# A change to a kernel

A Trainium2 kernel in Tile. Each change is traced through the code before it is run; then its result is given, and at the end why.

## The reference

~~~python
import numpy as np
import jax
import jax.numpy as jnp
def _softmax(x, axis=-1):
    return jax.nn.softmax(x, axis=axis)
def _gelu(x):
    return jax.nn.gelu(x, approximate=True)
def _silu(x):
    return jax.nn.silu(x)
def _sigmoid(x):
    return jax.nn.sigmoid(x)
def _layernorm(x, axis=-1, eps=1e-05):
    m = jnp.mean(x, axis=axis, keepdims=True)
    v = jnp.var(x, axis=axis, keepdims=True)
    return (x - m) / jnp.sqrt(v + eps)
def _scatter_add(tgt, idx, src, axis=0):
    return tgt.at[idx].add(src)
def _segment_sum(src, seg, n):
    return jax.ops.segment_sum(src, seg, n)
kernel_name = 'mk_seq_preln_d1_jaxref_r4_332231'
def setup_inputs(seed: int=0):
    np.random.seed(seed)
    _w = jnp.asarray
    def _L0_attn_setup():
        import jax, jax.numpy as jnp
        import numpy as np
        B, S, QD = (2, 1024, 512)
        H, D = (32, 64)
        INNER = H * D
        key = jax.random.key(seed)
        ks = jax.random.split(key, 6)
        scale = 1.0 / np.sqrt(QD)
        return {'hidden_states': jax.random.normal(ks[0], (B, S, QD), dtype=jnp.float32), 'Wq': jax.random.normal(ks[1], (QD, INNER), dtype=jnp.float32) * scale, 'Wk': jax.random.normal(ks[2], (QD, INNER), dtype=jnp.float32) * scale, 'Wv': jax.random.normal(ks[3], (QD, INNER), dtype=jnp.float32) * scale, 'Wo': jax.random.normal(ks[4], (INNER, QD), dtype=jnp.float32) * (1.0 / np.sqrt(INNER)), 'bo': jax.random.normal(ks[5], (QD,), dtype=jnp.float32) * 0.01}
    _L0_attn_in = _L0_attn_setup()
    def _L0_ffn_setup():
        import jax, jax.numpy as jnp
        import numpy as np
        E, TOP_K, D, H = (8, 2, 512, 352)
        B, S = (2, 512)
        key = jax.random.key(seed)
        ks = jax.random.split(key, 8)
        x = jax.random.normal(ks[0], (B, S, D), dtype=jnp.float32)
        gate_w = jax.random.normal(ks[1], (E, D), dtype=jnp.float32) * (1.0 / np.sqrt(D))
        gate_b = jax.random.normal(ks[2], (E,), dtype=jnp.float32) * 0.01
        bias = jnp.zeros((E,), dtype=jnp.float32)
        w1 = jax.random.normal(ks[3], (E, H, D), dtype=jnp.float32) * (1.0 / np.sqrt(D))
        b1 = jax.random.normal(ks[4], (E, H), dtype=jnp.float32) * 0.01
        w2 = jax.random.normal(ks[5], (E, D, H), dtype=jnp.float32) * (1.0 / np.sqrt(H))
        b2 = jax.random.normal(ks[6], (E, D), dtype=jnp.float32) * 0.01
        return {'x': x, 'gate_w': gate_w, 'gate_b': gate_b, 'bias': bias, 'w1': w1, 'b1': b1, 'w2': w2, 'b2': b2}
    _L0_ffn_in = _L0_ffn_setup()
    _d = {'L0_attn_hidden_states': _L0_attn_in['hidden_states'], 'L0_attn_Wq': _L0_attn_in['Wq'], 'L0_attn_Wk': _L0_attn_in['Wk'], 'L0_attn_Wv': _L0_attn_in['Wv'], 'L0_attn_Wo': _L0_attn_in['Wo'], 'L0_attn_bo': _L0_attn_in['bo'], 'L0_ffn_gate_w': _L0_ffn_in['gate_w'], 'L0_ffn_gate_b': _L0_ffn_in['gate_b'], 'L0_ffn_bias': _L0_ffn_in['bias'], 'L0_ffn_w1': _L0_ffn_in['w1'], 'L0_ffn_b1': _L0_ffn_in['b1'], 'L0_ffn_w2': _L0_ffn_in['w2'], 'L0_ffn_b2': _L0_ffn_in['b2']}
    _x0 = _d['L0_attn_hidden_states']
    _d['L0_attn_hidden_states'] = jax.random.normal(jax.random.fold_in(jax.random.key(seed), 1), (1, 2048, 512), dtype=_x0.dtype)
    del _x0
    return _d
def reference(L0_attn_hidden_states, L0_attn_Wq, L0_attn_Wk, L0_attn_Wv, L0_attn_Wo, L0_attn_bo, L0_ffn_gate_w, L0_ffn_gate_b, L0_ffn_bias, L0_ffn_w1, L0_ffn_b1, L0_ffn_w2, L0_ffn_b2):
    def _L0_attn_ref(hidden_states, Wq, Wk, Wv, Wo, bo):
        import jax, jax.numpy as jnp
        import numpy as np
        B, S, QD = (2, 1024, 512)
        H, D = (32, 64)
        INNER = H * D
        b, s, _ = hidden_states.shape
        def proj(W):
            return (hidden_states @ W).reshape(b, s, H, D).transpose(0, 2, 1, 3)
        q = jax.nn.relu(proj(Wq))
        k = jax.nn.relu(proj(Wk))
        v = proj(Wv)
        kv = jnp.einsum('bhsd,bhse->bhde', k, v)
        qkv = jnp.einsum('bhsd,bhde->bhse', q, kv)
        key_sum = k.sum(axis=2)
        normalizer = jnp.einsum('bhsd,bhd->bhs', q, key_sum)
        normalizer = jnp.clip(normalizer, 1e-06, None)[..., None]
        out = qkv / normalizer
        out = out.transpose(0, 2, 1, 3).reshape(b, s, INNER)
        return out @ Wo + bo
    def _L0_ffn_ref(x, gate_w, gate_b, bias, w1, b1, w2, b2):
        import jax, jax.numpy as jnp
        import numpy as np
        E, TOP_K, D, H = (8, 2, 512, 352)
        B, S = (2, 512)
        b, s, d = x.shape
        xf = x.reshape(-1, d)
        scores = xf @ gate_w.T + gate_b + bias
        top_scores, top_idx = jax.lax.top_k(scores, TOP_K)
        gates = jax.nn.softmax(top_scores, axis=-1)
        comb = jnp.sum(jax.nn.one_hot(top_idx, E, dtype=gates.dtype) * gates[..., None], axis=1)
        h = jax.nn.silu(jnp.einsum('td,ehd->teh', xf, w1) + b1)
        y = jnp.einsum('teh,edh->ted', h, w2) + b2
        out = jnp.einsum('ted,te->td', y, comb)
        return out.reshape(b, s, d)
    x = L0_attn_hidden_states
    x = x + _L0_attn_ref(_layernorm(x, axis=-1), L0_attn_Wq, L0_attn_Wk, L0_attn_Wv, L0_attn_Wo, L0_attn_bo)
    x = x + _L0_ffn_ref(_layernorm(x, axis=-1), L0_ffn_gate_w, L0_ffn_gate_b, L0_ffn_bias, L0_ffn_w1, L0_ffn_b1, L0_ffn_w2, L0_ffn_b2)
    return x
_drawn_inputs = setup_inputs
def setup_inputs(seed=0):
    import zlib
    import numpy as np
    out = dict(_drawn_inputs(seed))
    spreads = {'L0_ffn_bias': (0.0, 0.1)}
    factors = {'L0_ffn_b1': 8.0, 'L0_ffn_b2': 8.0}
    for name, (base, spread) in spreads.items():
        noise = np.random.default_rng([zlib.crc32(name.encode()), seed]).standard_normal(out[name].shape)
        drawn = base * np.exp(spread * noise) if base else spread * noise
        out[name] = jnp.asarray(drawn.astype(out[name].dtype))
    for name, factor in factors.items():
        out[name] = (out[name] * factor).astype(out[name].dtype)
    return out
~~~

## The kernel

This version passes the check below.

~~~python
from contextlib import ExitStack
from itertools import chain, repeat
import concourse.bass as bass
import concourse.tile as tile
from concourse import mybir
from concourse.bass import ds, ts
from concourse.masks import make_identity
from concourse._compat import with_exitstack
FP = mybir.dt.float32
FR = mybir.dt.float32r
BF = mybir.dt.bfloat16
I32 = mybir.dt.int32
U32 = mybir.dt.uint32
AF = mybir.ActivationFunctionType
ALU = mybir.AluOpType
AX = mybir.AxisListType
PSUM = bass.MemoryType.PSUM
DRAM = bass.MemoryType.DRAM
P = 128
N_TRASH = 2048 + 15 * P
@with_exitstack
def linear_attention__then__moe_kernel(
    ctx: ExitStack,
    tc: tile.TileContext,
    x: bass.AP,
    wq: bass.AP,
    wk: bass.AP,
    wv: bass.AP,
    wo: bass.AP,
    bo: bass.AP,
    gate_w: bass.AP,
    gate_b: bass.AP,
    bias: bass.AP,
    w1: bass.AP,
    b1: bass.AP,
    w2: bass.AP,
    b2: bass.AP,
    out: bass.AP,
):
    nc = tc.nc
    S, C = x.shape
    INNER = wq.shape[1]
    E, HF = b1.shape
    D = 64
    CC = C // P
    NT = S // P
    TB = 512
    TT = TB // P
    QW = 512
    NQ = INNER // QW
    PP = QW // P
    HQ = QW // D
    NH = -(-HF // P)
    HL = HF - (NH - 1) * P
    NTT = 2 * NT + E - 1
    J = NT
    EPS = 1e-5
    F1B = 2
    WARM = 10
    G1 = 9
    F1 = -(-(2 * G1 * P - E * (P - 1)) // P) // 2 * 2
    assert E * J == P and E * NT == P
    SB = NT + 1
    NB = E * SB
    SPARE = NTT - 2 * NT
    CX = C + 3
    NE = NTT - 2
    H1 = 16
    YB = 4
    const = ctx.enter_context(tc.tile_pool(name="const", bufs=1))
    fp1 = ctx.enter_context(tc.tile_pool(name="fp1", bufs=1))
    dram = ctx.enter_context(tc.tile_pool(name="dram", bufs=1, space=DRAM))
    ps = ctx.enter_context(tc.tile_pool(name="ps", bufs=2, space=PSUM))
    KB = 256
    W1N = E * CC * HF
    W2N = E * NH * C
    AREA = 2 * W1N + W2N
    area = const.tile([P, AREA], FR, name="area")
    def region(kb, n):
        return area[:, kb * KB : kb * KB + n]
    xT = [
        region(k0, 16 * KB).rearrange("p (l c s) -> p l c s", l=2, c=CC) for k0 in (0, 16, 32, 88)
    ]
    slot_s = [
        region(k0, 16 * KB).rearrange("p (c l n) -> p c l n", c=CC, l=2) for k0 in (48, 104)
    ]
    slot_n = [
        region(k0, 16 * KB).rearrange("p (c l n) -> p c l n", c=CC, l=2) for k0 in (64, 120)
    ]
    kvt = region(80, 4 * KB).rearrange("p (l a b) -> p l a b", l=2, a=PP)
    stage = region(84, 4 * KB).rearrange("p (l n) -> p l n", l=2)
    wos = [region(k0, 4 * KB).rearrange("p (l n) -> p l n", l=2) for k0 in (80, 84)]
    w1a = [
        area[:, l * W1N : (l + 1) * W1N].rearrange("p (e c h) -> p e c h", e=E, c=CC)
        for l in range(2)
    ]
    w1f = [area[:, l * W1N : (l + 1) * W1N] for l in range(2)]
    w2h = area[:, 2 * W1N :].rearrange("p (e k n) -> p e k n", e=E, k=NH)
    xnd = dram.tile([NT, P, 2, C], FR, name="xnd")
    kvd = dram.tile([NQ, P, 2, PP, P], FR, name="kvd")
    x1d = dram.tile([NT, P, C], FP, name="x1d")
    w1d = dram.tile([2, P, W1N], FR, name="w1d")
    NZ = E + SPARE
    assert N_TRASH == S + NZ * P
    xs_d = dram.tile([(NB + NZ) * P, CX], FP, name="xs_d")
    xs_b = xs_d.rearrange("(b p) c -> b p c", p=P)
    hd = dram.tile([NTT, P, HF], FP, name="hd")
    E2 = 3
    w2d = dram.tile([E2, HF + 1, C], FR, name="w2d")
    def acc_bank(name):
        return ps.tile([P, 512], FP, tag="acc", bufs=4, name=name)
    def mm_bank(name):
        return ps.tile([P, 512], FP, tag="mm", bufs=2, name=name)
    def aux_bank(name):
        return ps.tile([P, 512], FP, tag="aux", bufs=2, name=name)
    def mm3(o, lhs, rhs, start, stop):
        (lh, ll), (rh, rl) = lhs, rhs
        first = nc.tensor.matmul(o, lh, rh, start=start, stop=False)
        nc.tensor.matmul(o, lh, rl, start=False, stop=False)
        nc.tensor.matmul(o, ll, rh, start=False, stop=stop)
        return first
    def split(hi, lo, src, on=nc.vector):
        return nc.scalar.copy(hi, src), on.tensor_sub(lo, src, hi.bitcast(FP))
    def hold(held, behind):
        after = mybir.DependencyInfo(mybir.DependencyClass.Sync, mybir.DependencyReason.SCHED_ONLY)
        for ins in held:
            tc.add_manual_dep(ins.ins, behind.ins.name, after, reason="order")
    def words(engine, o, i):
        engine.dma_start(o.bitcast(FP), i.bitcast(FP))
    ident = const.tile([P, P], FP, name="ident")
    make_identity(nc, ident)
    eps = const.tile([P, 1], FP, name="eps")
    nc.vector.memset(eps, EPS)
    nc.scalar.activation(const.tile([P, 16], FP, tag="sm", bufs=3, name="sm")[:, 0:1], eps, AF.Sqrt)
    HB = 3
    hbuf = fp1.tile([P, HB, NH * P], FP, name="hbuf")
    rc = ctx.enter_context(tc.tile_pool(name="rc", bufs=1))
    frp = ctx.enter_context(tc.tile_pool(name="frp", bufs=1))
    rawp = tc.tile_pool(name="rawp", bufs=1, side="right")
    rows = ExitStack()
    rawp = rows.enter_context(rawp)
    attn = ExitStack()
    fpb = attn.enter_context(tc.tile_pool(name="fpb", bufs=1))
    frw = attn.enter_context(tc.tile_pool(name="frw", bufs=1))
    xs = {}
    def load_x(t):
        xs[t] = fpb.tile([P, C], FP, tag="x", bufs=3, name="xt")
        nc.sync.dma_start(xs[t], x[ts(t, P), :])
    raws = {}
    def raw_load(key, src):
        raws[key] = rawp.tile([P, CX], FP, tag="raw", bufs=4, name="raw")[:, 0:512]
        return nc.sync.dma_start(raws[key], src)
    def raw_split(key, hi, lo, on=nc.vector):
        return split(hi, lo, raws.pop(key), on)
    load_x(0)
    for c in range(CC):
        raw_load(("k", 0, c), wk[ts(c, P), ts(0, QW)])
    load_x(1)
    def norm(xt, dst):
        sm = const.tile([P, 16], FP, tag="sm", bufs=3, name="sm")
        st, mv, sd, rs = sm[:, 0:6], sm[:, 6:8], sm[:, 8:9], sm[:, 9:10]
        first = nc.vector.bn_stats(st, xt)
        nc.vector.bn_aggr(mv, st)
        root = nc.scalar.activation(sd, mv[:, 1:2], AF.Sqrt, bias=eps)
        nc.vector.reciprocal(rs, sd)
        last = nc.vector.tensor_scalar(dst, xt, mv[:, 0:1], rs, ALU.subtract, ALU.mult)
        return first, root, last
    def norm_sums(xt, more):
        sm = const.tile([P, 16], FP, tag="sm", bufs=3, name="sm")
        total, nm = (sm[:, n : n + 1] for n in range(2))
        nc.vector.scalar_tensor_tensor(xt, more, 1.0, xt, ALU.mult, ALU.add, accum_out=total)
        nc.vector.tensor_scalar_mul(nm, total, -1.0 / C)
        return sm
    def norm_end(xt, sm, dst):
        nm, ss, sd, rs, nr = (sm[:, n : n + 1] for n in range(1, 6))
        nc.scalar.activation(dst, xt, AF.Square, bias=nm, accum_out=ss)
        nc.scalar.activation(sd, ss, AF.Sqrt, bias=eps, scale=1.0 / C)
        nc.vector.reciprocal(rs, sd)
        nc.vector.tensor_mul(nr, nm, rs)
        nc.scalar.activation(dst, xt, AF.Identity, bias=nr, scale=rs)
    def transpose4(src, name):
        tp = aux_bank(name)
        tp3 = tp.rearrange("p (c s) -> p c s", c=4)
        for c in range(4):
            nc.tensor.transpose(tp3[:, c, :], src[:, ts(c, P)], ident)
        return tp3
    xns, gacc, kts, kacc = {}, {}, {}, {}
    def a_norm(t):
        xn = fpb.tile([P, C], FP, tag="xn", bufs=3, name="xn")
        ins = norm(xs.pop(t), xn)
        tp3 = transpose4(xn, "xtp")
        b, tt = divmod(t, TT)
        ins += split(xT[b][:, 0, :, ts(tt, P)], xT[b][:, 1, :, ts(tt, P)], tp3)
        xns[t] = frw.tile([P, 2, C], FR, tag="xs", bufs=3, name="xn_hl")
        ins += split(xns[t][:, 0, :], xns[t][:, 1, :], xn)
        words(nc.sync, xnd[t], xns[t])
        return ins
    def a_xn(s):
        xns[s] = frw.tile([P, 2, C], FR, tag="xs", bufs=3, name="xn_hl")
        words(nc.sync, xns[s], xnd[s % NT])
    def xt_parts(t, c):
        b, tt = divmod(t, TT)
        return xT[b][:, 0, c, ts(tt, P)], xT[b][:, 1, c, ts(tt, P)]
    def parts(slot, c):
        return slot[:, c, 0, :], slot[:, c, 1, :]
    def a_k(s):
        j, t = divmod(s, NT)
        pk = mm_bank("pk")
        for c in range(CC):
            mm3(pk, xt_parts(t, c), parts(slot_s[j % 2], c), c == 0, c == CC - 1)
        k = frp.tile([P, 2, QW], FR, tag="kk", bufs=2, name="k")
        relu = nc.scalar.activation(k[:, 0, :], pk, AF.Relu)
        nc.vector.scalar_tensor_tensor(
            k[:, 1, :], pk, 0.0, k[:, 0, :].bitcast(FP), ALU.max, ALU.subtract
        )
        kts[s] = k
        if t == 0:
            kacc[j] = fpb.tile([P, QW], FP, tag="kacc", bufs=2, name="kacc")
            nc.vector.tensor_scalar_max(kacc[j], pk, 0.0)
        else:
            nc.vector.scalar_tensor_tensor(kacc[j], pk, 0.0, kacc[j], ALU.max, ALU.add)
        return relu
    def a_g(s):
        j, t = divmod(s, NT)
        if t == 0:
            gacc[j] = [acc_bank(f"g{c}") for c in range(CC)]
        k, xn = kts.pop(s), xns.pop(s)
        for c in range(CC):
            mm3(
                gacc[j][c], (xn[:, 0, ts(c, P)], xn[:, 1, ts(c, P)]), (k[:, 0, :], k[:, 1, :]),
                t == 0, t == NT - 1,
            )
        if t == NT - 1:
            for c in range(CC):
                split(slot_n[1][:, c, 0, :], slot_n[1][:, c, 1, :], gacc[j][c])
    ksb = {}
    def a_kv(j):
        for p0 in range(0, PP, 2):
            pkv = aux_bank("pkv").rearrange("p (a l b) -> p a l b", a=2, l=2)
            for p in range(p0, p0 + 2):
                for c in range(CC):
                    w, g = slot_n[0][:, c], slot_n[1][:, c]
                    nc.tensor.matmul(
                        pkv[:, p - p0], w[:, 0, ts(p, P)], g[:, :, ts(p, P)],
                        start=c == 0, stop=False,
                    )
                    nc.tensor.matmul(
                        pkv[:, p - p0, 0, :], w[:, 1, ts(p, P)], g[:, 0, ts(p, P)],
                        start=False, stop=c == CC - 1,
                    )
            for r in range(0, P, D):
                o = slice(r, r + D)
                kv = fpb.tile([P, 2, D], FP, tag="kvs", bufs=1, name="kvs")[o]
                nc.scalar.copy(kv, pkv[o, :, 1, o])
                nc.vector.tensor_add(kv, kv, pkv[o, :, 0, o])
                split(kvt[o, 0, p0 : p0 + 2, o], kvt[o, 1, p0 : p0 + 2, o], kv)
        words(nc.sync, kvd[j], kvt)
        pks = aux_bank("pks")
        ka = frw.tile([P, 2, QW], FR, tag="xs", bufs=3, name="ka")
        split(ka[:, 0, :], ka[:, 1, :], kacc[j])
        for l in range(2):
            nc.tensor.matmul(pks, ones, ka[:, l, :], start=l == 0, stop=l == 1)
        ksb[j] = fpb.tile([P, QW], FP, tag="ksb", bufs=NQ, name="ksb")
        nc.scalar.copy(ksb[j], pks)
    qs, qTs, x1s, xn2s, x2Ts, ms, pos, pgs = {}, {}, {}, {}, {}, {}, {}, {}
    def b_x1(s):
        j, t = divmod(s, NT)
        x1s[s] = fpb.tile([P, C], FP, tag="x1", bufs=4, name="x1")
        if j == 0:
            load = nc.sync.dma_start(x1s[s], x[ts(t, P), :])
            if t < 4:
                hold([load], k_done[NQ * NT - 4])
            nc.gpsimd.tensor_add(x1s[s], x1s[s], bo_b)
        else:
            nc.sync.dma_start(x1s[s], x1d[t])
    def b_q(s):
        j, t = divmod(s, NT)
        pq = mm_bank("pq")
        for c in range(CC):
            mm3(pq, xt_parts(t, c), parts(slot_s[j % 2], c), c == 0, c == CC - 1)
        q = fpb.tile([P, QW], FP, tag="x", bufs=3, name="q")
        nc.scalar.activation(q, pq, AF.Relu)
        qs[s] = q
    def b_n(s):
        j, t = divmod(s, NT)
        q = qs[s]
        q3 = q.rearrange("p (h d) -> p h d", h=HQ)
        qk = fpb.tile([P, QW], FP, tag="kacc", bufs=2, name="qk")
        nc.vector.tensor_mul(qk, q, ksb[j])
        n = rc.tile([P, HQ, 1], FP, tag="n", bufs=2, name="n")
        nc.vector.tensor_reduce(n, qk.rearrange("p (h d) -> p h d", h=HQ), AX.X, ALU.add)
        nc.vector.tensor_scalar_max(n, n, 1e-6)
        nc.vector.reciprocal(n, n)
        qn = fpb.tile([P, QW], FP, tag="xn", bufs=3, name="qn")
        nc.vector.tensor_tensor(
            qn.rearrange("p (h d) -> p h d", h=HQ), q3, n.to_broadcast([P, HQ, D]), ALU.mult
        )
        qs[s] = qn
    def b_t(s):
        tp3 = transpose4(qs.pop(s), "qtp")
        qT = frw.tile([P, 2, PP, P], FR, tag="xs", bufs=3, name="qT")
        split(qT[:, 0], qT[:, 1], tp3)
        qTs[s] = qT
    def b_w(j, p):
        w = wos[(p + 1) % 2]
        raw_split(("o", j, p), w[:, 0, :], w[:, 1, :])
    def b_m(j, p):
        if p == 0:
            ms[j] = frp.tile([P, 2, PP, P], FR, tag="kk", bufs=2, name="kv_sb")
            words(nc.sync, ms[j], kvd[j])
        kv, w = ms[j], wos[(p + 1) % 2]
        pm = aux_bank("pm")
        mm3(pm, (kv[:, 0, p, :], kv[:, 1, p, :]), (w[:, 0, :], w[:, 1, :]), True, True)
        m = slot_n[j % 2][:, p]
        split(m[:, 0, :], m[:, 1, :], pm)
    def b_o(s):
        j, t = divmod(s, NT)
        po = acc_bank("po")
        qT = qTs.pop(s)
        for p in range(PP):
            mm3(po, (qT[:, 0, p, :], qT[:, 1, p, :]), parts(slot_n[j % 2], p), p == 0, p == PP - 1)
        pos[s] = po
    def b_add(s):
        j, t = divmod(s, NT)
        x1 = x1s.pop(s)
        nc.vector.tensor_add(x1, x1, pos.pop(s))
        yield
        nc.sync.dma_start(x1d[t], x1)
    def b_norm(s):
        t = s % NT
        x1 = x1s.pop(s)
        xn2 = rawp.tile([P, CX], FP, tag="raw", bufs=4, name="xn2")
        sm = norm_sums(x1, pos.pop(s))
        yield
        nc.sync.dma_start(out[ts(t, P), :], x1)
        norm_end(x1, sm, xn2[:, 0:C])
        xn2s[t] = xn2
    def b_t2(t):
        tp3 = transpose4(xn2s[t], "x2tp")
        x2T = frp.tile([P, CC, P], FP, tag="kk", bufs=2, name="x2T")
        nc.scalar.copy(x2T, tp3)
        x2Ts[t] = x2T
    route = {}
    scattered, loaded = {}, {}
    def apart(ins, others):
        for other in others:
            tc.declare_no_dep(ins.ins, other.ins, reason="other rows")
    def b_g(t):
        x2T = x2Ts.pop(t)
        pg = acc_bank("pg")
        for c in range(CC):
            nc.tensor.matmul(pg[:, 0:E], x2T[:, c, :], gw[:, c, :], start=c == 0, stop=c == CC - 1)
        pgs[t] = pg
    def b_s(t):
        pg = pgs.pop(t)
        sc = rc.tile([P, E], FP, tag="sc", bufs=2, name="sc")
        nc.vector.tensor_add(sc, pg[:, 0:E], gsum)
        top = rc.tile([P, 8], FP, tag="top", bufs=2, name="top")
        nc.vector.max(top, sc)
        at = rc.tile([P, 8], U32, tag="at", bufs=2, name="at")
        nc.vector.max_index(at, top, sc)
        ef = rc.tile([P, 2, 1], FP, tag="ef", bufs=3, name="ef")
        nc.vector.tensor_copy(ef[:, :, 0], at[:, 0:2])
        mk = rc.tile([P, 2, E], BF, tag="mk", bufs=3, name="mk")
        nc.vector.tensor_tensor(
            mk, iota8.to_broadcast([P, 2, E]), ef.to_broadcast([P, 2, E]), ALU.is_equal
        )
        nc.vector.tensor_add(m_all[:, t], mk[:, 0, :], mk[:, 1, :])
        more = xn2s[t][:, C:CX]
        nc.vector.tensor_sub(more[:, 0:1], top[:, 0:1], top[:, 1:2])
        nc.vector.tensor_copy(more[:, 1:2], at[:, 0:1])
        nc.vector.tensor_scalar_add(more[:, 2:3], part, float(S + t * P))
        route[t] = ef, mk
    def b_r(t):
        ef, mk = route.pop(t)
        pr = acc_bank("pr")
        nc.tensor.matmul(pr[:, 0:E], upper, m_all[:, t], start=True, stop=False)
        nc.tensor.matmul(pr[:, 0:E], ones_bf, macc, start=False, stop=True)
        nc.vector.tensor_add(macc, macc, m_all[:, t])
        mr = rc.tile([P, 2, E], FP, tag="mr", bufs=2, name="mr")
        nc.vector.tensor_tensor(
            mr, mk, pr[:, 0:E].rearrange("p (a e) -> p a e", a=1).to_broadcast([P, 2, E]), ALU.mult
        )
        rk = rc.tile([P, 2, 1], FP, tag="rk", bufs=2, name="rk")
        nc.vector.tensor_reduce(rk, mr, AX.X, ALU.add)
        nc.vector.scalar_tensor_tensor(
            place[:, t, :], ef[:, :, 0], float(SB * P), rk[:, :, 0], ALU.mult, ALU.add
        )
        xn2 = xn2s.pop(t)
        for n in range(2):
            ins = nc.gpsimd.indirect_dma_start(
                xs_d[:, :], at_place(t, n), xn2, None
            )
            apart(ins, scattered.values())
            apart(ins, loaded.values())
            scattered[t, n] = ins
    def at_place(t, n):
        return bass.IndirectOffsetOnAxis(place[:, t, n : n + 1].bitcast(U32), 0)
    def b_zero():
        pz = acc_bank("pz")
        nc.tensor.matmul(pz[0:1, 0:E], ones_bf[:, 0:1], macc, start=True, stop=True)
        nc.vector.tensor_add(behind, pz[0:1, 0:E], ends)
    def b_zeros(experts):
        for e in experts:
            at = nc.values_load(
                behind[0:1, e : e + 1], engines=[mybir.EngineType.SP], min_val=0,
                max_val=(NB - 1) * P,
                skip_runtime_bounds_check_because="an expert has no more rows than there are tokens",
            )
            ins = nc.sync.dma_start(xs_d[ds(at, P), :], xs_b[NB + SPARE + e])
            apart(ins, scattered.values())
            apart(ins, loaded.values())
            scattered["zero", e] = ins
    idle = fp1.tile([P, CX], FP, tag="f1", bufs=F1B, name="idle")[:, 0 : C // 2].bitcast(BF)
    nc.vector.memset(idle, 0.0)
    pw = aux_bank("pw")
    for _ in range(WARM):
        nc.tensor.matmul(pw, idle[:, 0:P], idle, start=True, stop=True)
    wk0 = [
        raw_split(
            ("k", 0, c), slot_s[0][:, c, 0, :], slot_s[0][:, c, 1, :],
            nc.gpsimd if c >= 2 else nc.vector,
        )
        for c in range(CC)
    ]
    n0 = a_norm(0)
    normed = {0: n0}
    hold([hi for hi, lo in wk0], n0[1])
    hold([lo for hi, lo in wk0[:2]], n0[2])
    hold([n0[6]], n0[4])
    hold([wk0[3][0], n0[5]], n0[3])
    n_w1 = W1N // 512
    NC = 2
    k_done = {}
    def a_step(s):
        j, t = divmod(s, NT)
        if j == 0:
            if t + 2 < NT:
                load_x(t + 2)
            if t + 1 < NT:
                ins = a_norm(t + 1)
                hold([ins[0]], normed[t][2 if t else 4])
                normed[t + 1] = ins
        if s + 1 >= NT and s + 1 < NQ * NT:
            a_xn(s + 1)
        if t == 8 and j + 1 < NQ:
            for c in range(CC):
                hold([raw_load(("k", j + 1, c), wk[ts(c, P), ts(j + 1, QW)])], k_done[s - 1])
        if t in (9, 10, 11, 12) and j + 1 < NQ:
            c = t - 9
            w = slot_s[(j + 1) % 2]
            raw_split(
                ("k", j + 1, c), w[:, c, 0, :], w[:, c, 1, :], nc.vector if j else nc.gpsimd
            )
        if t == 9 and j == NQ - 1:
            for c in range(CC):
                raw_load(("q", 0, c), wq[ts(c, P), ts(0, QW)])
        if t in (10, 11, 12, 13) and j == NQ - 1:
            c = t - 10
            raw_split(("q", 0, c), slot_s[0][:, c, 0, :], slot_s[0][:, c, 1, :])
        if t == 12:
            for c in range(CC):
                raw_load(("v", j, c), wv[ts(c, P), ts(j, QW)])
        if t in (13, 14):
            for c in (2 * t - 26, 2 * t - 25):
                raw_split(
                    ("v", j, c), slot_n[0][:, c, 0, :], slot_n[0][:, c, 1, :],
                    nc.vector if j else nc.gpsimd,
                )
        w = s - NT
        if 0 <= w < n_w1:
            if w == 0:
                hold([raw_load(("w1", 0), w1[:, ts(0, 512)])], k_done[s - 1])
            raw_split(("w1", w), stage[:, 0, :], stage[:, 1, :])
            for l in range(2):
                words(nc.sync, w1d[l][:, ts(w, 512)], stage[:, l, :])
            if w + 1 < n_w1:
                hold([raw_load(("w1", w + 1), w1[:, ts(w + 1, 512)])], k_done[s - 1])
        k_done[s] = a_k(s)
        if s:
            a_g(s - 1)
        if j and t == 2:
            a_kv(j - 1)
    for s in range(NC):
        a_step(s)
    class Late:
        def __getattr__(self, name):
            def start(*args, **kw):
                ins = getattr(nc.gpsimd, name)(*args, **kw)
                hold([ins], k_done[NC - 1])
                return ins
            return start
    pool = Late()
    ones_bf = rc.tile([P, P], BF, name="ones_bf")
    pool.memset(ones_bf, 1.0)
    ones = frw.tile([P, P], FR, name="ones")
    pool.tensor_copy(ones, ones_bf)
    upper = rc.tile([P, P], BF, name="upper")
    pool.affine_select(
        out=upper, in_=ones_bf, compare_op=ALU.is_gt, fill=0.0, base=0, pattern=[[1, P]],
        channel_multiplier=-1,
    )
    def temp():
        return fp1.tile([P, CX], FP, tag="f1", bufs=F1B, name="temp")
    def iota_fp(name, shape, pattern, base, mult, dt=FP):
        ti = temp()[:, 0 : shape[1]].bitcast(I32)
        pool.iota(ti, pattern=pattern, base=base, channel_multiplier=mult)
        tf = rc.tile(shape, dt, name=name)
        pool.tensor_copy(tf, ti)
        return tf
    iota = iota_fp("iota", [P, P], [[1, P]], 0, 0, BF)
    iota8 = iota[:, 0:E].rearrange("p (a e) -> p a e", a=1)
    part = iota_fp("part", [P, 1], [[0, 1]], 0, 1)
    ends = rc.tile([1, E], FP, name="ends")
    nc.vector.tensor_scalar_mul(ends, iota[0:1, 0:E], float(SB * P))
    behind = rc.tile([1, E], I32, name="behind")
    e_of = rc.tile([P, 1], FP, name="e_of")
    nc.vector.tensor_scalar(e_of, part, 1.0 / E, -(E - 1) / (2.0 * E), ALU.mult, ALU.add)
    nc.vector.tensor_scalar(e_of, e_of, 12582912.0, 12582912.0, ALU.add, ALU.subtract)
    nc.vector.scalar_tensor_tensor(e_of, e_of, -float(E), part, ALU.mult, ALU.add)
    e_sb = rc.tile([P, 1], FP, name="e_sb")
    nc.vector.tensor_scalar_mul(e_sb, e_of, float(SB))
    e_bf = rc.tile([P, 1], BF, name="e_bf")
    nc.vector.tensor_copy(e_bf, e_of)
    tables = frp.tile([P, 3, P], BF, tag="hT", bufs=2, name="tables")
    same, upto, before = (tables[:, n] for n in range(3))
    nc.vector.tensor_scalar(
        same.rearrange("p (t e) -> p t e", e=E), iota8.to_broadcast([P, NT, E]), e_of, None,
        ALU.is_equal,
    )
    for o, op in ((upto, ALU.is_ge), (before, ALU.is_gt)):
        pool.affine_select(
            out=o, in_=same, compare_op=op, fill=0.0, base=0, pattern=[[1, P]],
            channel_multiplier=-1,
        )
    m01 = const.tile([P, 2], FP, name="m01")
    nc.vector.tensor_scalar(m01[:, 0:1], part, E - 0.5, None, ALU.is_lt)
    nc.vector.tensor_scalar(m01[:, 1:2], part, E - 0.5, None, ALU.is_gt)
    spare = rc.tile([1, NTT], BF, name="spare")
    nc.vector.tensor_scalar(
        spare, iota[0:1, 0:NTT], -float(2 * NT), 0.0, ALU.add, ALU.max
    )
    nc.vector.tensor_scalar_add(spare, spare, float(NB))
    macc = rc.tile([P, E], BF, name="macc")
    nc.vector.memset(macc, 0.0)
    m_all = rc.tile([P, NT, E], BF, name="m_all")
    nc.vector.memset(m_all, 0.0)
    place = const.tile([P, NT, 2], I32, name="place")
    zero = temp()
    pool.memset(zero[:, 0 : C + 1], 0.0)
    pool.memset(zero[:, C + 1 : C + 2], -1.0)
    for b in range(NT + NZ):
        pool.dma_start(out[S + b * P : S + (b + 1) * P, :], zero[:, 0:C])
    for b in range(NZ):
        pool.tensor_scalar(zero[:, C + 2 : CX], part, float(2 * S + b * P), None, ALU.add)
        pool.dma_start(xs_b[NB + b], zero)
    for e in range(E2):
        pool.dma_start(w2d[e, 0:HF].bitcast(FP), w2[e])
        pool.dma_start(w2d[e, HF : HF + 1].bitcast(FP), b2[e : e + 1, :])
    gb = temp()[:, 0 : 2 * E].rearrange("p (l e) -> p l e", l=2)
    pool.dma_start(gb[:, 0, :], gate_b.partition_broadcast(P))
    pool.dma_start(gb[:, 1, :], bias.partition_broadcast(P))
    gsum = const.tile([P, E], FP, name="gsum")
    pool.tensor_add(gsum, gb[:, 0, :], gb[:, 1, :])
    gw = rc.tile([P, CC, E], FP, name="gw")
    pool.dma_start(gw, gate_w.rearrange("(c p) e -> p c e", p=P))
    bo_b = fpb.tile([P, C], FP, name="bo_b")
    pool.dma_start(bo_b, bo.partition_broadcast(P))
    b1m = const.tile([P, HF], FR, name="b1m")
    b1r = temp()[:, 0:HF]
    pool.memset(b1r, 0.0)
    for n in range(2):
        pool.dma_start(b1r[n * E : (n + 1) * E, :], b1)
    b1h = temp()[:, 0:HF]
    pool.tensor_copy(b1m, b1r)
    pool.tensor_copy(b1h, b1m.bitcast(FP))
    pool.tensor_sub(b1r, b1r, b1h)
    pool.tensor_scalar(b1h, b1h, m01[:, 0:1], None, ALU.mult)
    pool.tensor_scalar(b1r, b1r, m01[:, 1:2], None, ALU.mult)
    pool.tensor_add(b1m, b1h, b1r)
    pool.memset(area[:, 80 * KB : 84 * KB].bitcast(FP), 0.0)
    for s in range(NC, NQ * NT):
        a_step(s)
    b_x1(0)
    b_x1(1)
    a_g(NQ * NT - 1)
    def load_o(j, p):
        raw_load(("o", j, p), wo[j * QW + p * P : j * QW + (p + 1) * P, :])
    def load_w1(l, e):
        n = CC * HF
        words(nc.gpsimd, w1f[l][:, e * n : (e + 1) * n], w1d[l][:, e * n : (e + 1) * n])
    NI = NTT + NTT % 2
    n_used = const.tile([1, 1], I32, name="n_used")
    lists = const.tile([1, 2, NI], I32, name="lists")
    sel2 = const.tile([P, NI, 1], FR, name="sel2")
    taken = rc.tile([P, 1], FP, name="taken")
    e_all = const.tile([P, NI], FP, name="e_all")
    def small(tag, dt=FP, n=1):
        return rc.tile([P, n], dt, tag=tag, bufs=2, name=tag)
    def assign(g):
        i0, i1 = ((0, F1), (F1, NTT))[g]
        n = i1 - i0
        pn = acc_bank("pn")
        nc.tensor.matmul(
            pn[:, 0:1], m_all.rearrange("p t e -> p (t e)"), ones_bf[:, 0:1], start=True, stop=True
        )
        n_bf = small("n_bf", BF)
        nc.vector.tensor_copy(n_bf, pn[:, 0:1])
        yield
        pc = acc_bank("pc")
        for k, w in enumerate((upto, before, same)[: 3 - g]):
            nc.tensor.matmul(pc[:, k : k + 1], w, n_bf, start=True, stop=True)
        jj = small("jj", n=2)
        nc.vector.tensor_scalar(
            jj, pc[:, 0:2], 1.0 / P, (P - 1) / (2.0 * P), ALU.mult, ALU.add
        )
        nc.vector.tensor_scalar(jj, jj, 12582912.0, 12582912.0, ALU.add, ALU.subtract)
        used = small("used")
        nc.vector.tensor_sub(used, jj[:, 0:1], jj[:, 1:2])
        if g == 0:
            full = small("full")
            nc.vector.scalar_tensor_tensor(
                full, jj[:, 1:2], -float(P), pc[:, 2:3], ALU.mult, ALU.add
            )
            nc.vector.tensor_scalar(used, full, P - 0.5, used, ALU.is_gt, ALU.mult)
        else:
            nc.vector.tensor_sub(used, used, taken)
        used_bf = small("used_bf", BF)
        nc.vector.tensor_copy(used_bf, used)
        block = small("block", BF)
        nc.vector.tensor_add(block, e_sb, jj[:, 1:2])
        yield
        pi = acc_bank("pi")
        nc.tensor.matmul(pi[:, 0:1], upper, used_bf, start=True, stop=True)
        nth = small("nth")
        nc.vector.tensor_copy(nth, pi[:, 0:1])
        sel = rc.tile([P, NTT - F1], BF, tag="sel", bufs=1, name="sel")[:, 0:n]
        nc.vector.tensor_scalar(sel, iota[:, 0:n], nth, used, ALU.is_equal, ALU.mult)
        if g == 0:
            nc.vector.tensor_scalar(taken, nth, float(F1), used, ALU.is_lt, ALU.mult)
        yield
        pe = acc_bank("pe")
        for k, w in enumerate((e_bf, block, ones_bf[:, 0:1])[: 2 + g]):
            nc.tensor.matmul(pe[0:1, k * n : (k + 1) * n], w, sel, start=True, stop=True)
        nc.tensor.matmul(
            pe[:, 3 * n : 4 * n], e_bf.to_broadcast([P, P]), sel, start=True, stop=True
        )
        if g == 0:
            nc.vector.tensor_copy(
                lists[:, :, i0:i1], pe[0:1, 0 : 2 * n].rearrange("p (l n) -> p l n", l=2)
            )
        else:
            nc.vector.tensor_copy(lists[:, 0, i0:i1], pe[0:1, 0:n])
            off = rc.tile([1, NTT - F1], BF, name="off")
            nc.vector.scalar_tensor_tensor(
                off, pe[0:1, 2 * n : 3 * n], 0.5, spare[:, i0:i1], ALU.is_lt, ALU.mult
            )
            nc.vector.tensor_add(lists[:, 1, i0:i1], off, pe[0:1, n : 2 * n])
            pu = acc_bank("pu")
            nc.tensor.matmul(pu[0:1, 0:1], used_bf, ones_bf[:, 0:1], start=True, stop=True)
            nc.vector.tensor_copy(n_used, pu[0:1, 0:1])
        po2 = mm_bank("po2")
        nc.tensor.matmul(
            po2[:, 0:n], same, sel, start=True, stop=True
        )
        nc.scalar.copy(sel2[:, i0:i1, 0], po2[:, 0:n])
        nc.vector.tensor_copy(e_all[:, i0:i1], pe[:, 3 * n : 4 * n])
        yield
    xgs, xgTs = {}, {}
    HA = 10
    def number(k, i, engine, most):
        return ds(
            nc.values_load(
                lists[0:1, k, i : i + 1], engines=[engine], min_val=0, max_val=most,
                skip_runtime_bounds_check_because="it is the number of an expert, or of a block",
            ),
            1,
        )
    def c_block(i):
        return number(1, i, mybir.EngineType.SP, NB + SPARE - 1)
    def c_x(i):
        xg = fp1.tile([P, CX], FP, tag="f1", bufs=F1B, name="xg")
        ins = nc.sync.dma_start(xg, xs_b[c_block(i)].rearrange("a p c -> (a p) c"))
        if i < F1:
            apart(ins, [z for k, z in scattered.items() if k[0] == "zero" or k[0] >= G1])
            loaded[i] = ins
        xgs[i] = xg
    def c_t(i):
        tp3 = transpose4(xgs[i], "xgtp")
        if i < HA:
            xgT = region(106 + 4 * (i % 3), 4 * KB).rearrange("p (l c s) -> p l c s", l=2, c=CC)
        else:
            xgT = frp.tile([P, 2, CC, P], FR, tag="kk", bufs=2, name="xgT")
        split(xgT[:, 0], xgT[:, 1], tp3)
        xgTs[i] = xgT
        nc.vector.tensor_copy(known[:, :, i], xgs.pop(i)[:, C:CX])
    known = const.tile([P, 3, NI], FP, name="known")
    gates = const.tile([P, NI], FP, name="gates")
    dest = const.tile([P, NI], I32, name="dest")
    def c_gate(i0, i1):
        n = i1 - i0
        dif, e0, tok = (known[:, k, i0:i1] for k in range(3))
        first = rc.tile([P, H1], FP, tag="first", bufs=1, name="first")[:, 0:n]
        nc.vector.tensor_tensor(first, e0, e_all[:, i0:i1], ALU.is_equal)
        nc.vector.scalar_tensor_tensor(dif, first, -0.5, dif, ALU.add, ALU.mult)
        nc.scalar.activation(gates[:, i0:i1], dif, AF.Tanh)
        nc.vector.scalar_tensor_tensor(dest[:, i0:i1], first, -float(S), tok, ALU.mult, ALU.add)
        nc.vector.tensor_scalar(gates[:, i0:i1], gates[:, i0:i1], 0.5, 0.5, ALU.mult, ALU.add)
    NS = NQ * NT
    for s in range(NS - NT):
        j, t = divmod(s, NT)
        b_x1(s + 2)
        b_q(s)
        b_n(s)
        if s == 0:
            for p in range(PP):
                load_o(0, p)
            b_w(0, 0)
        if s == 1:
            a_kv(NQ - 1)
            for p in range(PP):
                if p + 1 < PP:
                    b_w(0, p + 1)
                b_m(0, p)
        if s >= 2:
            b_o(s - 2)
            for _ in b_add(s - 2):
                pass
        if s >= 1:
            b_t(s - 1)
        if t == 4:
            for c in range(CC):
                raw_load(("q", j + 1, c), wq[ts(c, P), ts(j + 1, QW)])
        if t in (5, 6, 7, 8):
            c = t - 5
            w = slot_s[(j + 1) % 2]
            raw_split(("q", j + 1, c), w[:, c, 0, :], w[:, c, 1, :])
        if t == 9:
            for p in range(PP):
                load_o(j + 1, p)
        if t in (10, 11, 12, 13):
            b_w(j + 1, t - 10)
            b_m(j + 1, t - 10)
    def load_w2(e, k, w):
        n = (NH - 1) * P
        w = w[:, e].bitcast(FP)
        if e < E2:
            src = w2d[e].bitcast(FP)
            if k < NH - 1:
                nc.sync.dma_start(
                    w[:, 0 : NH - 1, :], src[0:n, :].rearrange("(k p) n -> p k n", p=P)
                )
            else:
                nc.sync.dma_start(w[0 : HL + 1, NH - 1, :], src[n : HF + 1, :])
        elif k < NH - 1:
            nc.sync.dma_start(
                w[:, 0 : NH - 1, :], w2[e, 0:n, :].rearrange("(k p) n -> p k n", p=P)
            )
        else:
            nc.sync.dma_start(w[0:HL, NH - 1, :], w2[e, n:HF, :])
            nc.sync.dma_start(w[HL : HL + 1, NH - 1, :], b2[e : e + 1, :])
    def prep_w2(on):
        e, k = pieces.pop(0)
        n = P if k < NH - 1 else HL + 1
        hi, lo = w2h[:n, e, k, :], w2l[:n, e, k, :]
        if e < E2:
            nc.scalar.copy(lo, hi.bitcast(FP))
            nc.vector.tensor_sub(lo, hi.bitcast(FP), lo.bitcast(FP))
            nc.gpsimd.tensor_sub(hi, hi.bitcast(FP), lo.bitcast(FP))
        else:
            nc.scalar.copy(hi, lo.bitcast(FP))
            on.tensor_sub(lo, lo.bitcast(FP), hi.bitcast(FP))
    pieces = [(e, k) for e in (*range(E2), *range(5, E), 3, 4) for k in range(NH)]
    ordered = ctx.enter_context(ExitStack())
    ordered.enter_context(
        tc.manual_schedule(
            engines={
                mybir.EngineType.PE, mybir.EngineType.DVE, mybir.EngineType.Activation,
                mybir.EngineType.SP,
            }
        )
    )
    w1_at = [
        (0, 0, 5), (0, 1, 5), (1, 1, 6), (1, 2, 6), (1, 3, 7), (1, 4, 7), (1, 5, 8), (1, 6, 8),
        (1, 7, 9), (0, 2, 9), (0, 3, 10), (0, 4, 10), (0, 5, 13), (0, 6, 13), (0, 7, 14), (1, 0, 14),
    ]
    steps = assign(0)
    for t in range(NT):
        s = NS - NT + t
        b_q(s)
        if t >= 4:
            b_s(t - 4)
        if t >= 3:
            b_t2(t - 3)
        b_n(s)
        if t >= 4:
            b_r(t - 4)
        if t in (G1 + 3, G1 + 4):
            next(steps)
        b_o(s - 2)
        rest = b_norm(s - 2) if t >= 2 else b_add(s - 2)
        next(rest)
        b_t(s - 1)
        next(rest, None)
        if s + 2 < NS:
            b_x1(s + 2)
        if t >= 3:
            b_g(t - 3)
        if t in (G1 + 3, G1 + 4):
            next(steps)
        if t in (NT - 2, NT - 1):
            c_x(t - NT + 2)
        for l, e, t0 in w1_at:
            if t == t0:
                load_w1(l, e)
    for e in range(E2):
        for k in (0, NH - 1):
            load_w2(e, k, w2h)
    b_s(NT - 4)
    b_t(NS - 1)
    b_o(NS - 2)
    rest = b_norm(NS - 2)
    next(rest)
    b_t2(NT - 3)
    b_r(NT - 4)
    next(rest, None)
    c_t(0)
    c_x(2)
    b_o(NS - 1)
    rest = b_norm(NS - 1)
    next(rest)
    b_g(NT - 3)
    b_t2(NT - 2)
    b_s(NT - 3)
    next(rest, None)
    c_t(1)
    c_x(3)
    attn.close()
    cw = ctx.enter_context(tc.tile_pool(name="cw", bufs=1, reuse_waits="tile"))
    w2l = cw.tile([P, E, NH, C], FR, name="w2l")
    nc.vector.memset(hbuf[:, :, HF:], 0.0)
    nc.vector.memset(hbuf[:, :, HF : HF + 1], 1.0)
    hTs, hslot = {}, {}
    def c_e(i):
        return number(0, i, mybir.EngineType.PE, E - 1)
    def c_h(i):
        e = c_e(i)
        xgT = xgTs.pop(i)
        ph = mm_bank("ph")
        for c in range(CC):
            mm3(
                ph[:, 0:HF], (xgT[:, 0, c, :], xgT[:, 1, c, :]),
                (w1a[0][:, e, c, :], w1a[1][:, e, c, :]), c == 0, False,
            )
        nc.tensor.matmul(
            ph[:, 0:HF], sel2[:, i, :].to_broadcast([P, P]), b1m, start=False, stop=True
        )
        hslot[i] = hbuf[:, (i if i < H1 else i + 1) % HB, :]
        nc.scalar.activation(hslot[i][:, 0:HF], ph[:, 0:HF], AF.Silu)
    def h_out(i):
        nc.sync.dma_start(hd[i], hslot.pop(i)[:, 0:HF])
    def h_in(n):
        i = y_order[n]
        hslot[i] = hbuf[:, (n + 1) % HB, :]
        nc.sync.dma_start(hslot[i][:, 0:HF], hd[i])
    def c_ht(i):
        h = hslot.pop(i)
        tp = aux_bank("htp").rearrange("p (k s) -> p k s", k=4)
        for k in range(NH):
            nc.tensor.transpose(tp[:, k, :], h[:, ts(k, P)], ident)
        hT = frp.tile([P, 2, NH, P], FR, tag="hT", bufs=2, name="hT")
        split(hT[:, 0], hT[:, 1], tp[:, 0:NH, :])
        hTs[i] = hT
    pys = {}
    def c_y(i):
        e = c_e(i)
        hT = hTs.pop(i)
        py = acc_bank("py")
        for k in range(NH):
            n = P if k < NH - 1 else HL + 1
            mm3(
                py, (hT[:n, 0, k, :], hT[:n, 1, k, :]), (w2h[:n, e, k, :], w2l[:n, e, k, :]),
                k == 0, k == NH - 1,
            )
        pys[i] = py
    y_order = [*range(H1 - HB, H1), *range(H1 - HB)]
    assert (H1 - HB) % HB == 1
    steps = assign(1)
    def c_next(i):
        if i < NE:
            c_t(i)
        if i + 2 < NE:
            c_x(i + 2)
    loads = [(e, k) for e in (5, 6, 7, 3, 4) for k in (0, NH - 1)]
    for i in range(H1):
        c_h(i)
        if i < H1 - HB:
            h_out(i)
        if i == 0:
            b_r(NT - 3)
            b_g(NT - 2)
            b_s(NT - 2)
            b_t2(NT - 1)
        if i == 1:
            b_r(NT - 2)
            b_g(NT - 1)
            b_s(NT - 1)
        if i == 2:
            b_r(NT - 1)
            b_zero()
        if i >= 2:
            next(steps, None)
        c_next(i + 2)
        if 3 <= i < 7:
            b_zeros((2 * i - 6, 2 * i - 5))
        if i == 7:
            rows.close()
            yp = ctx.enter_context(tc.tile_pool(name="yp", bufs=1, side="right", reuse_waits="tile"))
        if i % 4 != 2 and loads:
            load_w2(*loads.pop(0), w2l)
        if i >= 3:
            for on in (nc.gpsimd, nc.vector)[: len(pieces)]:
                prep_w2(on)
        if i == H1 - 1:
            c_ht(y_order[0])
            h_in(HB)
    assert not pieces and not loads
    c_gate(0, H1)
    last_of = {
        t: max(min(F1 + 2 * t + E, 2 * (G1 - 1) + E), 2 * t + E) for t in range(NT)
    }
    added, merged = {}, {}
    def y_out(i):
        ys = yp.tile([P, C], FP, tag="y", bufs=YB, name="ys")
        nc.scalar.activation(ys, pys.pop(i), AF.Identity, scale=gates[:, i : i + 1])
        added[i] = nc.gpsimd.indirect_dma_start(
            out[:, :], bass.IndirectOffsetOnAxis(dest[:, i : i + 1].bitcast(U32), 0), ys, None,
            compute_op=ALU.add,
        )
        apart(added[i], [z for k, z in added.items() if k < i])
        apart(added[i], merged.values())
    def merge(t):
        merged[t] = nc.gpsimd.dma_start(
            out[ts(t, P), :], out[S + t * P : S + (t + 1) * P, :], accum_op=ALU.add,
            max_dma_last_dim=4096,
        )
        apart(merged[t], [z for i, z in added.items() if i > last_of[t]])
    for n, i in enumerate(y_order):
        if n + 1 < H1:
            c_ht(y_order[n + 1])
        if n + 1 + HB < H1:
            h_in(n + 1 + HB)
        c_y(i)
        if n == H1 - 1:
            c_h(H1)
            c_next(H1 + 2)
            c_ht(H1)
        y_out(i)
    for i in range(H1, NE):
        if i + 1 < NE:
            c_h(i + 1)
            c_gate(i, i + 1)
            c_next(i + 3)
        else:
            c_gate(i, i + 1)
        c_y(i)
        if i + 1 < NE:
            c_ht(i + 1)
        y_out(i)
        for t in range(NT):
            if last_of[t] + 2 == i:
                merge(t)
    more = nc.values_load(
        n_used[0:1, 0:1], min_val=0, max_val=NTT - F1,
        skip_runtime_bounds_check_because="no more tiles than these can be in use",
    )
    with tc.If(more > NE - F1):
        for i in range(NE, NTT):
            c_x(i)
            c_t(i)
            c_gate(i, i + 1)
            c_h(i)
            c_ht(i)
            c_y(i)
            y_out(i)
    for t in range(NT):
        if t not in merged:
            merge(t)
_SHAPE = (1, 2048, 512)
def kernel(**inputs):
    import numpy as np
    import concourse.bacc as bacc
    from concourse.bass_utils import run_bass_kernel_spmd
    a = {n: np.asarray(v) for n, v in inputs.items()}
    x = a["L0_attn_hidden_states"]
    w1 = a["L0_ffn_w1"]
    e, h, d = w1.shape
    given = {
        "x": x.reshape(x.shape[0] * x.shape[1], x.shape[2]),
        "wq": a["L0_attn_Wq"],
        "wk": a["L0_attn_Wk"],
        "wv": a["L0_attn_Wv"],
        "wo": a["L0_attn_Wo"],
        "bo": a["L0_attn_bo"],
        "gate_w": a["L0_ffn_gate_w"].T,
        "gate_b": a["L0_ffn_gate_b"],
        "bias": a["L0_ffn_bias"],
        "w1": w1.reshape(e, h, d // P, P).transpose(3, 0, 2, 1).reshape(P, -1),
        "b1": a["L0_ffn_b1"],
        "w2": a["L0_ffn_w2"].transpose(0, 2, 1),
        "b2": a["L0_ffn_b2"],
    }
    nc = bacc.Bacc(
        "TRN2", target_bir_lowering=False, num_devices=1, dynamic_dma_scratch_size=2048
    )
    arrays, args = {}, []
    for name, v in given.items():
        v = np.ascontiguousarray(v)
        arrays[f"in_{name}"] = v
        args.append(
            nc.dram_tensor(f"in_{name}", v.shape, mybir.dt.from_np(v.dtype), kind="ExternalInput").ap()
        )
    rows = _SHAPE[1] + N_TRASH
    args.append(nc.dram_tensor("out_0", (rows, _SHAPE[2]), FP, kind="ExternalOutput").ap())
    with tile.TileContext(nc, schedule_with_timeline_sim=True) as tc:
        linear_attention__then__moe_kernel(tc, *args)
    r = run_bass_kernel_spmd(nc, [arrays], core_ids=[0])
    return r.results[0]["out_0"][: _SHAPE[1]].reshape(_SHAPE)
~~~

## The check

Each version is built for the chip and then run in the instruction-level simulator with its race detector on. The run must end, and the outputs must be finite and agree with the reference within bounds. A version can fail by a data race, a semaphore race, a deadlock, NaN or inf, wrong values, a read of memory that it has not written, or a refusal by the build. The simulator fills memory that was never written with NaN and refuses most reads of bytes that still belong to an earlier tile. Tile gives a tile its slot at its first write; tiles of one tag take their slots in the order in which the code first writes them, while other ready work may be reordered; a deadlock over slots is found when the kernel is built.

## Change 1, to the kernel above

~~~diff
--- before.py
+++ after.py
@@ -66,7 +66,6 @@
     CX = C + 3
     NE = NTT - 2
     H1 = 16
-    YB = 4
     const = ctx.enter_context(tc.tile_pool(name="const", bufs=1))
     fp1 = ctx.enter_context(tc.tile_pool(name="fp1", bufs=1))
     dram = ctx.enter_context(tc.tile_pool(name="dram", bufs=1, space=DRAM))
@@ -136,9 +135,9 @@
     hbuf = fp1.tile([P, HB, NH * P], FP, name="hbuf")
     rc = ctx.enter_context(tc.tile_pool(name="rc", bufs=1))
     frp = ctx.enter_context(tc.tile_pool(name="frp", bufs=1))
-    rawp = tc.tile_pool(name="rawp", bufs=1, side="right")
-    rows = ExitStack()
-    rawp = rows.enter_context(rawp)
+    rawp = ctx.enter_context(
+        tc.tile_pool(name="rawp", bufs=1, side="right", reuse_waits="tile")
+    )
     attn = ExitStack()
     fpb = attn.enter_context(tc.tile_pool(name="fpb", bufs=1))
     frw = attn.enter_context(tc.tile_pool(name="frw", bufs=1))
@@ -407,7 +406,7 @@
                 max_val=(NB - 1) * P,
                 skip_runtime_bounds_check_because="an expert has no more rows than there are tokens",
             )
-            ins = nc.sync.dma_start(xs_d[ds(at, P), :], xs_b[NB + SPARE + e])
+            ins = nc.sync.dma_start(xs_d[ds(at, P), C:CX], xs_b[NB + SPARE + e][:, C:CX])
             apart(ins, scattered.values())
             apart(ins, loaded.values())
             scattered["zero", e] = ins
@@ -667,6 +666,7 @@
         nc.vector.tensor_copy(e_all[:, i0:i1], pe[:, 3 * n : 4 * n])
         yield
     xgs, xgTs = {}, {}
+    RAW0 = 7
     HA = 10
     def number(k, i, engine, most):
         return ds(
@@ -679,7 +679,10 @@
     def c_block(i):
         return number(1, i, mybir.EngineType.SP, NB + SPARE - 1)
     def c_x(i):
-        xg = fp1.tile([P, CX], FP, tag="f1", bufs=F1B, name="xg")
+        if RAW0 <= i < H1 + 2:
+            xg = rawp.tile([P, CX], FP, tag="raw", bufs=4, name="xg")
+        else:
+            xg = fp1.tile([P, CX], FP, tag="f1", bufs=F1B, name="xg")
         ins = nc.sync.dma_start(xg, xs_b[c_block(i)].rearrange("a p c -> (a p) c"))
         if i < F1:
             apart(ins, [z for k, z in scattered.items() if k[0] == "zero" or k[0] >= G1])
@@ -751,7 +754,8 @@
                     w[:, 0 : NH - 1, :], src[0:n, :].rearrange("(k p) n -> p k n", p=P)
                 )
             else:
-                nc.sync.dma_start(w[0 : HL + 1, NH - 1, :], src[n : HF + 1, :])
+                nc.sync.dma_start(w[0:HL, NH - 1, :], src[n:HF, :])
+                nc.sync.dma_start(w[HL : HL + 1, NH - 1, :], src[HF : HF + 1, :])
         elif k < NH - 1:
             nc.sync.dma_start(
                 w[:, 0 : NH - 1, :], w2[e, 0:n, :].rearrange("(k p) n -> p k n", p=P)
@@ -813,9 +817,11 @@
         for l, e, t0 in w1_at:
             if t == t0:
                 load_w1(l, e)
-    for e in range(E2):
-        for k in (0, NH - 1):
-            load_w2(e, k, w2h)
+    loads = [(e, k) for e in (*range(E2), 5, 6, 7, 3, 4) for k in (0, NH - 1)]
+    def next_w2():
+        if loads:
+            e, k = loads.pop(0)
+            load_w2(e, k, w2h if e < E2 else w2l)
     b_s(NT - 4)
     b_t(NS - 1)
     b_o(NS - 2)
@@ -826,6 +832,7 @@
     next(rest, None)
     c_t(0)
     c_x(2)
+    next_w2()
     b_o(NS - 1)
     rest = b_norm(NS - 1)
     next(rest)
@@ -835,6 +842,8 @@
     next(rest, None)
     c_t(1)
     c_x(3)
+    for _ in range(3):
+        next_w2()
     attn.close()
     cw = ctx.enter_context(tc.tile_pool(name="cw", bufs=1, reuse_waits="tile"))
     w2l = cw.tile([P, E, NH, C], FR, name="w2l")
@@ -891,7 +900,7 @@
             c_t(i)
         if i + 2 < NE:
             c_x(i + 2)
-    loads = [(e, k) for e in (5, 6, 7, 3, 4) for k in (0, NH - 1)]
+    ask = {3: (7, 8), 4: (9,), 5: (), 6: (10, 11)}
     for i in range(H1):
         c_h(i)
         if i < H1 - HB:
@@ -910,14 +919,13 @@
             b_zero()
         if i >= 2:
             next(steps, None)
-        c_next(i + 2)
+        c_t(i + 2)
         if 3 <= i < 7:
             b_zeros((2 * i - 6, 2 * i - 5))
-        if i == 7:
-            rows.close()
-            yp = ctx.enter_context(tc.tile_pool(name="yp", bufs=1, side="right", reuse_waits="tile"))
-        if i % 4 != 2 and loads:
-            load_w2(*loads.pop(0), w2l)
+        for k in ask.get(i, (i + 4 if i < 3 else i + 5,)):
+            if k < H1 + 4:
+                c_x(k)
+        next_w2()
         if i >= 3:
             for on in (nc.gpsimd, nc.vector)[: len(pieces)]:
                 prep_w2(on)
@@ -929,9 +937,10 @@
     last_of = {
         t: max(min(F1 + 2 * t + E, 2 * (G1 - 1) + E), 2 * t + E) for t in range(NT)
     }
+    LAG = 4
     added, merged = {}, {}
     def y_out(i):
-        ys = yp.tile([P, C], FP, tag="y", bufs=YB, name="ys")
+        ys = rawp.tile([P, CX], FP, tag="raw", bufs=4, name="ys")[:, 0:C]
         nc.scalar.activation(ys, pys.pop(i), AF.Identity, scale=gates[:, i : i + 1])
         added[i] = nc.gpsimd.indirect_dma_start(
             out[:, :], bass.IndirectOffsetOnAxis(dest[:, i : i + 1].bitcast(U32), 0), ys, None,
@@ -968,7 +977,7 @@
             c_ht(i + 1)
         y_out(i)
         for t in range(NT):
-            if last_of[t] + 2 == i:
+            if last_of[t] + LAG == i:
                 merge(t)
     more = nc.values_load(
         n_used[0:1, 0:1], min_val=0, max_val=NTT - F1,
~~~

### Trace

1. Hunks in order.
   - `YB` goes.
   - `rawp` becomes a `ctx` pool on the right, with `reuse_waits="tile"`. It keeps tag "raw", 4 slots.
   - `b_zeros` copies only columns `C:CX` (512..514) of `xs_d`.
   - `RAW0 = 7` is new. `c_x(i)` for 7 <= i < 18 takes a "raw" slot, all others "f1".
   - `load_w2` for e < 3 splits the last piece into rows 0..95 and row 96.
   - `loads` is now one list of 16 entries, drained by `next_w2`: four calls before `attn.close()`, then one per trip.
   - `ask` sets when `c_x` is called.
   - The `yp` pool goes. `ys` is a "raw" tile sliced to `0:C`.
   - The merge delay goes from 2 to `LAG = 4`.

2. Constants: NT=16, E=8, NTT=39, NE=37, SPARE=7, NZ=15, SB=17, NB=136, CX=515, H1=16, G1=9. F1: 2304-1016=1288, 11 blocks rounded up, floored to an even number: 10.

3. Pool lifetime. Could the longer `rawp` run out of space? `cw` already opened beside an open `rawp` in the old code, and `yp` came only after `rows.close()`. The new code never opens `yp`, so nothing on the right is larger than the four 2060-byte raw tiles that already stood beside `cw`. No growth.

4. `c_x` coverage. 0 and 1 are loaded in the t loop, 2 and 3 after it. Trips 0, 1, 2 give 4, 5, 6; trip 3 gives 7, 8; trip 4 gives 9; trip 5 none; trip 6 gives 10, 11; trip 7 gives 12; trip 14 gives 19; trip 15 asks for 20, stopped by `k < H1 + 4`. Then `c_next(18)` does `c_t(18)` and `c_x(20)`, and trip 16 of the later loop does `c_t(19)` and `c_x(21)`. `c_t(i + 2)` covers 2..17. Each index is loaded once before its `c_t`.

5. Do the raw slots cycle under the manual order? The last `xn2` (t=15) is consumed by the scatters in `b_r(15)` at trip 2, before 7 is asked for. 7, 8, 9, 10 fill four slots. 11 at trip 6 reuses 7's, freed by `c_t(7)` at trip 5. 12 at trip 7 reuses 8's, freed by `c_t(8)` at trip 6. 14 at trip 9 needs `c_t(10)` at trip 8. 17 at trip 12 needs `c_t(13)` at trip 11. `c_t(17)` at trip 15 is the last reader before the first `ys`. No tile waits for an instruction placed after it.

6. The f1 slots. 4 waits for `c_t(2)`, earlier in trip 0; 5 for `c_t(3)` in trip 1; 6 for `c_t(4)` in trip 2. 18 and 19 at trips 13 and 14 follow `c_t(6)` at trip 4. 20 follows `c_t(18)`. This closes too.

7. Block numbers. `c_x(7..9)` read `lists` written by `assign(0)`. `assign(1)` advances at trips 2, 3, 4, 5, and its fourth piece writes `lists[..., 10:39]` at trip 5. `c_x(10)` is at trip 6, after the list write and after `b_zeros((6, 7))` of the same trip. Loads 7..9 now stand after late scatters and some zero copies. `apart` covers keys "zero" and t >= 9, and those tiles are the blocks already full after nine token tiles (`full > P - 0.5`), so the addresses are disjoint.

8. w2 loads. Before the trips: (0,0), (0,2), (1,0), (1,2). Trips 0 and 1: (2,0), (2,2). Trips 2..11: experts 5, 6, 7, 3, 4. The list empties at trip 11, so the assert on `loads` holds. `w2l` is first named at trip 2, after its definition. `prep_w2` takes (0,0),(0,1) at trip 3, (5,0) at trip 7, (6,0) at trip 9, (7,0) at trip 10, (3,0) at trip 12 and (4,0) at trip 13. The corresponding loads are at trips 2, 4, 6, 8 and 10. The HF row lands on partition 96 from `src[HF : HF + 1]`, which is the `b2` row the Pool queue wrote into `w2d`. Complete.

9. Merges. `last_of` is 18 for t=0, 24 for t=3..8, 32 for t=12 and 38 for t=15. With LAG 4, t=0 merges at 22 and t=12 at 36. t=13..15 merge in the final loop. The exemption is still only for i > `last_of[t]`, so later merges drop no needed edge.

10. `ys[:, 0:C]` is written in full by the activation, then read by the indirect DMA. Legal, no unwritten byte.

11. Now `b_zeros`: who writes columns 0:512 of the rows behind an expert's last row? Writers of `xs_d` are:
   - the `dma_start(xs_b[NB + b], zero)` copies, only blocks 136..150;
   - the scatters, only rows `e*2176 + rank` for real tokens;
   - `b_zeros`, now `xs_d[ds(at, P), C:CX]`.
   
   With for instance 500 rows for an expert, rows 500..511 of its fourth block have only columns 512..514 written.

12. Are they read? `c_x` loads the entire block: `xs_b[c_block(i)]` into `xg` of `[P, CX]`. The first ten tiles are full blocks. Partly filled blocks are picked by `assign(1)`, where `used` is `jj0 - jj1 - taken` with `jj` rounded up, so each expert's last partial block appears among tiles 10..38. The 4096 assignments would have to divide into multiples of 128 for every one of 8 experts to avoid this, which routed data does not do. In the old code the copy supplied zeros for all 515 columns there.

13. What follows the read? The check fills unwritten memory with NaN, so the block that `c_x` reads from `xs_d` holds NaN in columns 0:512 of the padding rows. If that read is let through, `xg` holds the NaN, and `c_t` transposes `xg` and splits it, giving NaN in `xgT` (NaN minus NaN for the low half). `c_h` multiplies: at least the padding rows of `ph` would be NaN. Silu, the transpose, `c_y` and `ys` would carry them on.

14. Can the gate or the destination keep them harmless? `known` is columns C:CX, so e0=-1 and `dest` = 4096 or more, within 6016 rows. The gate multiplies NaN and cannot cancel it. `added[i]` would then add NaN rows into the trash rows of `out`, the external output tensor. `merge` reads only rows 2048..4095, so a purely row-confined NaN would miss the returned slice. If the transpose is evaluated as the product `in.T @ identity`, NaN times 0 also spreads to the real tokens. The Trainium skill's tensor engine page gives that formula but does not state NaN handling. In both cases NaN is read from `xs_d` on the way.

15. Weighing. Space, slots, lists, w2 order and merges close. The fault is the narrowed copy in `b_zeros`, met at the first partial block, on every schedule. It would show as NaN. A simulator naming the unwritten read itself (G) is the nearest alternative. A pass would need the NaN to go unnoticed.

Verdict before the run: it produces NaN or inf (chance of passing: 9 in 100).

### Result

The version produced NaN or inf.

~~~text
NonfiniteError: xs_d_71 has 18944 nan elements, 28.7378640776699%
~~~

## Trying a fix

Steps 11 and 12 found it. The message's 28.7378640776699% makes 18944 of 65920 elements, the 128 by 515 block of `xs_d` that `c_x` reads; 18944 is 37 rows of 512 columns left by `C:CX`. The repair must write those columns before the whole-block read.

~~~diff
--- before.py
+++ after.py
@@ -407,5 +407,5 @@
                 skip_runtime_bounds_check_because="an expert has no more rows than there are tokens",
             )
-            ins = nc.sync.dma_start(xs_d[ds(at, P), C:CX], xs_b[NB + SPARE + e][:, C:CX])
+            ins = nc.sync.dma_start(xs_d[ds(at, P), :], xs_b[NB + SPARE + e])
             apart(ins, scattered.values())
             apart(ins, loaded.values())
~~~

The copy again fills all 515 columns of the 128 rows behind each expert's last one, so every partial block is fully written. Tiles 10 and up are loaded after the last `b_zeros` and keep their dependency on it. No space or slot is added. What remains is a fault the first one hid, in the raw slots shared by `xg` and `ys`, the moved w2 loads or the later merges; the orders recounted for these close. Chance of passing: 89 in 100.

The patched version passed the check.

The run confirms that with full-width padding rows the whole changed version passes; it was not run on a chip. The patch cures the fault: the bytes are now written before they are read. It gives up the narrowed copy in `b_zeros` and keeps the rest of the change, adding no order beyond what that copy had before. The raw slots, moved w2 loads and later merges passed together; none was tested alone.

## Why change 1 failed

The check fills memory that was never written with NaN, and `c_x` loads whole blocks, so each byte of a partly filled block needs a writer. Before the change the full-width copy in `b_zeros` was that writer for the rows behind an expert's last one. On a chip the bytes would be whatever DRAM held, and `dest` sends padding rows outside the returned slice; only a transpose multiplying NaN or inf, stale or computed from stale values, by the identity's zeros could reach real tokens (not run).

The trace in hindsight. The verdict was right, and steps 11 and 12 decided it. One sentence of step 12 is false, without bearing on the verdict: the old copy did not supply zeros for all 515 columns. The source blocks hold zeros in columns 0:513, -1.0 in column 513 (`pool.memset(zero[:, C + 1 : C + 2], -1.0)`) and a trash row number in column 514, as step 14 itself uses. The message reports NaN already in `xs_d`, so the spread through `xgT`, `ph` and the trash rows in steps 13 and 14 was not observed, and step 14's alternative about the transpose product stays open. The patched version passed, which agrees with step 15 that space, slots, lists, w2 order and merges close.

To carry over. When a fill of padding is narrowed to the columns thought to matter, compare its columns with those the later whole-block load reads, and find a writer for each remaining column in partly filled blocks.
